# A change to a kernel

A Trainium2 kernel in raw Bass. Each change is traced through the code before it is run; then its result is given, and at the end why.

## The inputs

From the reference program:

~~~python
kernel_name = 'mk_adj_preln_d2_adj_r2_905e27'
~~~

The reference program's inputs, by name, type and shape:

~~~text
x: float32 [3327, 256]
adj: float32 [3327, 3327]
L0_gnn_W: float32 [256, 256]
L0_gnn_b: float32 [256]
L1_gnn_W1: float32 [256, 64]
L1_gnn_W2: float32 [64, 64]
L1_gnn_W3: float32 [256, 64]
L1_gnn_U1: float32 [2, 256, 256]
L1_gnn_U2: float32 [2, 256, 256]
L1_gnn_U3: float32 [2, 256, 256]
L1_gnn_gamma: float32 [256]
L1_gnn_beta: float32 [256]
~~~

## The kernel

This version passes the check below. Parts that the changes do not touch are left out, as marked.

~~~python
import math
import concourse.bass as bass
from concourse.bass import OrderedEngineSet
from concourse import mybir
from contextlib import ExitStack
FP32 = mybir.dt.float32
BF16 = mybir.dt.bfloat16
FP16 = mybir.dt.float16
I32 = mybir.dt.int32
ALU = mybir.AluOpType
ACT = mybir.ActivationFunctionType
AX = mybir.AxisListType
P = 128
N = 3327
D = 256
DA = 64
DC = D // P
NT = (N + P - 1) // P
NP = NT * P
TAIL = N - (NT - 1) * P
HALF = NP // 2
# ... lines 22 to 24 left out
BITS = float(1 << 23)
FIRST_T = (0.67657238, 1.78427799)
FIRST_MEAN = (-0.63995741, -0.94682075)
TOP_BITS = 15
TOP = float(1 << TOP_BITS)
FIRST = tuple(c + TOP_BITS * (1.0 - f) for c, f in zip((24.513, -121.681), FIRST_T))
MEAN_LEAST = -30.0
EVALS_SCALAR = (2, 2)
AIM = (12.8, 10.37)
# ... lines 34 to 36 left out
GUARD = 0.25
SETTLED = 33.0
CEILING = 1.0001 * TOP
# ... lines 40 to 43 left out
MOST = max(PICKS)
TAKE = 3.0e38
MARGIN = 10.0
# ... lines 47 to 59 left out
LOGIT_CHUNKS = [(c, min(CHUNK, HALF_N - c)) for c in range(0, HALF_N, CHUNK)]
NL = len(LOGIT_CHUNKS)
LOGITS_EARLY = list(range(min(2, NL)))
LOGITS_LATE = list(range(min(2, NL), NL))
# ... lines 64 to 67 left out
TEAMS = [(k, min(TEAM, NT - k)) for k in range(0, NT, TEAM)]
NTEAM = len(TEAMS)
# ... lines 70 to 73 left out
def graph_layers(nc, x, adj, w0, b0, w1, w2, w3, u1, u2, u3, gamma, beta, out):
    ctx = ExitStack()
    with ctx:
        def sb(name, shape, dt=FP32):
            return ctx.enter_context(nc.sbuf_tensor(name, shape, dt))
        def sem(name):
            return ctx.enter_context(nc.semaphore(name))
# ... lines 81 to 92 left out
        expo_all = sb("expo", [P, 2, NP])
        expo = [expo_all[:, b, :] for b in range(2)]
# ... lines 95 to 104 left out
        sieve = probs_t[:, HALF:NP]
# ... lines 106 to 136 left out
        x1_homes = [(home.rearrange("p (t d) -> p t d", t=n), n) for home, n in (
            (expo[0][:, 0:13 * D], 13), (k_all[:, 1, 0:6 * D], 6), (k_all[:, 0, 2 * D:6 * D], 4), (late_home[:, 0:3 * D], 3))]
# ... lines 139 to 150 left out
        maxes = sb("maxes", [P, NL])
        below_max_all = sb("below_max", [P, 2, 2])
        neg_max = [below_max_all[:, b, 0:1] for b in range(2)]
        neg_least = [below_max_all[:, b, 1:2] for b in range(2)]
# ... lines 155 to 161 stand in the diff
        kept_inv_all = sb("kept_inv", [P, 2])
        kept_inv = [kept_inv_all[:, b:b + 1] for b in range(2)]
        found = sb("found", [P, 2, 8])
        tried = [[found[:, b, 2 * r:2 * r + 1] for r in range(2)] for b in range(2)]
        minus_under = [[found[:, b, 2 * r + 1:2 * r + 2] for r in range(2)] for b in range(2)]
        total = [found[:, b, 4:5] for b in range(2)]
        target = [found[:, b, 5:6] for b in range(2)]
        slack = [found[:, b, 6:7] for b in range(2)]
        last_cut = [found[:, b, 7:8] for b in range(2)]
        acts = sb("acts", [P, 8])
        cells = sb("cells", [P, 8])
        first = acts[:, 0:1]
        bias = acts[:, 1:2]
        signs = acts[:, 2:3]
        lack = acts[:, 3:4]
        neg_count = acts[:, 4:5]
# ... lines 178 to 181 left out
        mine = sb("mine", [P, 16])
        lead = sb("lead", [P, 2, 16])
# ... lines 184 to 188 left out
        points = [mine[:, 2 * r:2 * r + 2] for r in range(2)]
        point = points[0]
        cuts = [mine[:, 7:8], mine[:, 0:1]]
        my_total = mine[:, 4:5]
        my_target = mine[:, 5:6]
        my_slack = mine[:, 6:7]
        goal = mine[:, 3:4]
        bracket = mine[:, 8:12]
        goal_by_side = mine[:, 12:16]
        ends_t = sb("ends_t", [P, 4])
        ends_c = sb("ends_c", [P, 4])
# ... lines 200 to 206 stand in the diff
        k_other = cells[:, 2:3]
        spare = stats[:, :, :].rearrange("p t e -> p (t e)")
        rest = sb("rest", [P, BEST])
        sorted_e = sb("sorted_e", [P, MOST])
        prefix = sb("prefix", [P, MOST + 1])
        mass = prefix[:, 0:1]
        row_powers = sb("row_powers", [P, 2])
        power = row_powers[:, 0:1]
        below = row_powers[:, 1:2]
        ranks = sb("ranks", [P, 8])
        lists = [sieve[:, HALF - 3 * MOST:HALF], scraps[:, N - N % 4 - 12 * MOST:N - N % 4].bitcast(FP32)]
# ... lines 218 to 221 left out
        top8 = sorted_e[:, 0:8]
        csum = prefix[:, 0:9]
        keep8 = sorted_e[:, 8:16]
# ... lines 225 to 243 left out
        x_in = [sem(f"x_in_{g}") for g in range(NTEAM)]
# ... lines 245 to 267 left out
        low_second = sem("low_second")
# ... lines 269 to 284 left out
        keys_out = sem("keys_out")
        team_stored = [sem(f"team_stored_{b}") for b in range(2)]
        queries_out = sem("queries_out")
# ... lines 288 to 293 left out
        proj_out = sem("proj_out")
        first_turned = sem("first_turned")
# ... lines 296 to 301 stand in the diff
        hi_made = sem("hi_made")
        lo_made = sem("lo_made")
# ... lines 304 to 352 left out
        V, A, G, T = nc.vector, nc.scalar, nc.gpsimd, nc.tensor
# ... lines 354 to 379 left out
        def convolve_all(eng, convolve):
            convolve(at(0, 0), at(0, 1), first=True)
            with eng.Fori(0, NT // 4) as i:
                for j in range(1, 5):
                    convolve(at(i, j), at(i, j + 1))
        def is_last(t):
            return isinstance(t, int) and t == NT - 1
        def tile3(buf, t):
            return buf[:, t, :] if isinstance(t, int) else buf[:, bass.ds(t, 1), :].rearrange("p a d -> p (a d)")
        def tile4(buf, t, part):
# ... lines 390 to 395 stand in the diff
            return ap.rearrange("p a b -> p (a b)")
        block = ctx.enter_context(nc.Block())
        @block.sync
        def _(sp):
            def spread(v):
                return v.rearrange("(a n) -> a n", a=1).broadcast_to([P, D])
# ... lines 402 to 406 left out
            sp.dma_start(xcur[0:TAIL, NT - 1, :], x[(NT - 1) * P:N, :]).then_inc(x_in[NTEAM - 1], DMA)
# ... lines 408 to 420 left out
            with sp.Fori(0, NT // 4) as i:
# ... lines 422 to 425 left out
            def load_q(s, m, b):
# ... lines 427 to 433 stand in the diff
                        load_q(0, 0, b)
                sp.wait_ge(queries_out, g + 1)
# ... lines 436 to 441 left out
            for b in range(2):
                sp.wait_ge(team_stored[b], DMA * stores_of(NTEAM + (NTEAM + b) % 2))
            for b in range(2):
                sp.dma_start(flat(s_tile[b][:, :, :]), s_dram[tile_of(0, b)]).then_inc(s_in[0][b], DMA)
            for t in range(2, 4):
                sp.wait_ge(logits_ready[0], (t - 1) * NL)
# ... lines 448 to 455 left out
            for t in range(NT):
# ... lines 457 to 460 left out
                if t + 4 < NT:
                    sp.wait_ge(logits_ready[0], (t + 3) * NL)
# ... lines 463 to 469 left out
                if t == NT - 2:
                    sp.wait_ge(logits_ready[0], NT * NL)
# ... lines 472 to 488 left out
            def load_first_result():
                sp.wait_ge(logits_ready[1], NT * NL)
# ... lines 491 to 496 left out
            def load(t, m, b):
                if is_last(t):
                    load_first_result()
                if not (isinstance(t, int) and t >= NT - 2):
                    sp.wait_ge(logits_ready[1], (t + 1) * NL)
# ... lines 502 to 513 left out
            sp.dma_start(out[(NT - 1) * P:N, :], y_all[0:TAIL, NT - 1, :]).then_inc(out_done, DMA)
            sp.wait_ge(out_done, DMA * 3)
        @block.gpsimd
        def _(pool):
# ... lines 518 to 545 left out
            def load_adj(t, m, b):
                pool.wait_ge(adj_flipped, (t - 1) * NA + 8)
                pool.wait_ge(col_added, t + 1)
                if is_last(t):
                    G.memset(natural[b][:, :], 0.0)
                    pool.drain()
                    pool.dma_start(natural[b][0:TAIL, 0:N], adj[(NT - 1) * P:N, :]).then_inc(nat_in[b], DMA)
                else:
                    pool.dma_start(natural[b][:, 0:N], adj[bass.ds(t * P, P), :]).then_inc(nat_in[b], DMA)
            pool.wait_ge(x_in[NTEAM - 2], DMA)
# ... lines 556 to 567 left out
            for g, (t0, n) in enumerate(TEAMS):
                pool.wait_ge(high_second, g + 1)
                for t in range(t0, t0 + n):
                    last = G.tensor_tensor(parts[:, t, D:2 * D], xcur[:, t, :], parts[:, t, 0:D], ALU.subtract)
                last.then_inc(low_second, 1)
            pool.wait_ge(x1_stored, DMA * NTEAM)
            def diffused_low(t, m, b):
                pool.wait_ge(fb_ready[0], t + 2)
                G.tensor_tensor(tile4(both, tile_of(m, b), 1), xfb[:, :], tile4(both, tile_of(m, b), 0), ALU.subtract).then_inc(lo_ready[0], 1)
            def probs_low(t):
                for c in range(NP // LO_CHUNK):
# ... lines 579 to 583 left out
                    last = G.tensor_tensor(natural_lo[:, cols], window[:, cols], natural_hi[:, cols], ALU.subtract)
                last.then_inc(lo_made, 1)
            def add_x(t, m, b):
                pool.wait_ge(y_out[0], t + 2)
# ... lines 588 to 598 stand in the diff
                    diffused_low(t, m, b)
                if not (isinstance(t, int) and t >= NT - 2):
                    few(t + 2, b)
                if not (isinstance(t, int) and t == 0):
# ... lines 603 to 608 left out
            def twice(two):
                return two.rearrange("p (a d) -> p a d", a=1).broadcast_to([P, 2, 2])
            def pairs(four):
                return four.rearrange("p (a d) -> p a d", a=2)
            def first_bracket(t, m, b):
                pool.wait_ge(expo_ready[1], t + 1)
                ends, whole = lead[:, b, 8:12], found[:, b, 4:5]
                G.tensor_tensor(aims[:, :], found[:, b, 1:4:2], found[:, b, 6:7].broadcast_to([P, 2]), ALU.add)
# ... lines 617 to 648 left out
                G.tensor_scalar(lead[:, b, 12:16], sides[:, :], lead[:, b, 3:4], None, ALU.mult).then_inc(lead_ready, 1)
# ... lines 650 to 664 left out
        def _(act):
# ... lines 666 to 670 left out
            for g, (t0, n) in enumerate(TEAMS):
# ... lines 672 to 677 left out
                A.activation(parts[:, t0:t0 + n, 0:D], x1_all[:, t0:t0 + n, :], ACT.Copy).then_inc(high_first, 1)
            def move_flipped(tile, g):
# ... lines 680 to 684 left out
                A.activation(flat(s_buf[q][:, k0:k0 + n, :]), flip_ps[1][:, :].bitcast(BF16)[:, 0:n * P], ACT.Copy).then_inc(adj_moved_s, 1)
            def turned_out(t):
                act.wait_ge(conv_turned, t + 1)
                A.activation(flat(xt[:, :, :]), pv_ps[:, 0:D], ACT.Copy).then_inc(conv_turned_out, 1)
            def multiplied_weights():
                act.wait_ge(w1_flipped, 1)
                A.activation(w1_turned, pv_ps[0:DA, 0:D], ACT.Copy).then_inc(w1_moved, 1)
# ... lines 692 to 695 left out
            def convolve(tile, after, first=False):
# ... lines 697 to 704 left out
                A.activation(row_n[:, bass.ds(t, 1)], conv_ps[b][:, D:D + 1], ACT.Copy).then_inc(conv_out, 1)
# ... lines 706 to 713 left out
            def query_key(t, m, b):
# ... lines 715 to 718 left out
                A.activation(q_stage[q_rows, :], flip_ps[1][q_rows, 0:P], ACT.Copy).then_inc(qk_out, 1)
# ... lines 720 to 727 left out
            def queries(g):
                t0, n = TEAMS[g]
                act.wait_ge(projected, g + 1)
                if len(by_half(t0, n)) > 1:
                    act.wait_ge(keys_out, g + 1)
                if g >= 2:
                    act.wait_ge(team_stored[g % 2], DMA * stores_of(g))
                for h, k0, k1 in by_half(t0, n):
                    rows, cols = slice(DA * (1 - h), DA * (2 - h)), slice((k0 - t0) * P, (k1 - t0) * P)
                    last = A.activation(q_team[g % 2][rows, cols], flip_ps[g % 2][rows, cols], ACT.Copy)
                last.then_inc(queries_out, 1)
            def turned_x(g):
                n = TEAMS[g][1]
                act.wait_ge(first_turned, g + 1)
                A.activation(turned_team[g % 2][:, 0:n * D], lg[g % 2][:, 0:n * D], ACT.Copy).then_inc(first_x, 1)
            deviation(0)
            for g, (t0, n) in enumerate(TEAMS):
# ... lines 745 to 747 left out
                for t in range(t0, t0 + n):
                    A.activation(xcur[:, t, :], x1_all[:, t, :], ACT.Relu, scale=rstd[:, t:t + 1], bias=mean[:, t:t + 1]).then_inc(
# ... lines 750 to 753 left out
                A.activation(parts[:, t0:t0 + n, 0:D], xcur[:, t0:t0 + n, :], ACT.Copy).then_inc(high_second, 1)
                if g >= 2:
                    queries(g - 2)
            turned_x(NTEAM - 1)
            queries(NTEAM - 2)
            queries(NTEAM - 1)
            act.wait_ge(x1_stored, DMA * NTEAM)
            for s in range(2):
                act.drain()
                r0, r1 = DA * s, DA * (s + 1)
                def exponentials(t, b):
                    act.wait_ge(logits_copied[s], t + 1)
                    A.activation(expo[b][:, 0:N], expo[b][:, 0:N], ACT.Exp, bias=neg_max[b],
                                 accum_out=total[b])
                    A.activation(centre[:, :], expo[b][:, N:N + 1], ACT.Relu, bias=neg_least[b])
                    act.drain()
                    A.activation(first[:, :], total[b].bitcast(I32), ACT.Copy, scale=FIRST_T[s], bias=(FIRST[s] + FIRST_MEAN[s] * MEAN_LEAST) * BITS)
# ... lines 771 to 790 stand in the diff
                    last = A.activation(minus_under[b][r], neg_count[:, :], ACT.Identity, scale=tried[b][r], bias=lack[:, :])
                    if s == 1 and r == 1:
                        last.then_inc(expo_ready[1], 1)
                        return
                    act.drain()
                    power, by, after = (POWER, last_bias, last_cut[b]) if r == 1 else (SCALAR_POWER[s], bias, tried[b][1])
                    A.activation(step_by[:, :], minus_under[b][r].bitcast(I32), ACT.Identity, scale=-power, bias=by[:, :])
                    act.drain()
# ... lines 799 to 804 stand in the diff
                    act.wait_ge(fb_turned[s], t + 1)
                    if s == 0:
                        act.wait_ge(lo_ready[0], t + 1)
                    A.activation(xfb[:, 0:D], s_ps[:, 0:D], ACT.Copy, scale=row_inv[:, bass.ds(tile_of(m, b), 1)])
                    last = A.activation(xfb[:, D:2 * D], s_ps[:, 0:D] if s == 0 else s_ps[:, D:2 * D], ACT.Copy,
                                        scale=col_inv[:, bass.ds(tile_of(m, b), 1)])
                    if s == 0:
                        act.drain()
                        last = A.activation(tile4(both, tile_of(m, b), 0), xfb[:, :], ACT.Copy)
                    last.then_inc(fb_ready[s], 1)
                def high_part(t):
                    act.wait_ge(probs_ready[0], t + 1)
                    act.wait_ge(hi_turned, t * DMA + DMA)
                    for h in range(2):
                        cols = slice(h * HALF, (h + 1) * HALF)
                        A.activation(natural_hi[:, cols], window[:, cols], ACT.Copy).then_inc(hi_made, 1)
                def attended(t, m, b):
                    act.wait_ge(pv_done[0], t + 1)
                    act.wait_ge(xa_stored[0][b], DMA * (m + 1))
                    A.activation(ht[b][:, :], kept_ps[0][:, 0:D], ACT.Copy, scale=kept_inv[b]).then_inc(xa_ready[0], 1)
# ... lines 825 to 827 left out
                def turned_out(t):
                    act.wait_ge(x_turned[0], t + 1)
                    A.activation(flat(xfbt[:, :, :]), flip_ps[1][:, :], ACT.Copy)
                    A.activation(flat(xt[:, :, :]), pv_ps[:, D:2 * D], ACT.Copy).then_inc(x_t_ready[0], 1)
                def result_out(t):
                    act.wait_ge(y_done[0], t + 2)
                    act.wait_ge(y_stored[0], t * DMA + DMA)
                    A.activation(y_tile[:, :], pv_ps[:, 0:D], ACT.Copy).then_inc(y_out[0], 1)
# ... lines 836 to 867 left out
                def step(t, m, b):
                    more = not (isinstance(t, int) and t >= NT - 2)
                    for g, (k0, n) in enumerate(P_GROUPS):
                        act.wait_ge(p_flipped, t * NG + g + 2)
                        A.activation(probs_t[:, k0 * P:(k0 + n) * P], flip_ps[g % 2][:, 0:n * P], ACT.Copy).then_inc(p_moved, 1)
# ... lines 873 to 879 left out
                    A.activation(ht[b][:, :], pv_ps[:, 0:D], ACT.Copy, scale=kept_inv[b]).then_inc(xa_ready[1], 1)
                    if more:
                        refine(b, 1)
# ... lines 883 to 885 left out
                    A.activation(flat(xfbt[:, :, :]), flip_ps[1][:, :], ACT.Copy)
                    A.activation(flat(xt[:, :, :]), pv_ps[:, D:2 * D], ACT.Copy).then_inc(x_t_ready[1], 1)
                    if not is_last(t):
# ... lines 889 to 891 left out
                    A.activation(y, pv_ps[:, 0:D], ACT.Copy, accum_out=y_sum[:, :]).then_inc(y_out[1], 1)
                    act.drain()
                    A.activation(mean[:, column], y_sum[:, :], ACT.Copy, scale=-1.0 / D)
                    act.drain()
                    A.activation(turned[:, 0:D], y, ACT.Square, bias=mean[:, column], accum_out=var[:, column]).then_inc(y_moments, 1)
# ... lines 897 to 903 stand in the diff
                    first_end(NT - 1, NT // 2 - 1, 1)
# ... lines 905 to 909 left out
        def _(pe):
# ... lines 911 to 989 left out
            for g, (t0, n) in enumerate(TEAMS):
                if g + 1 < NTEAM:
                    turn_x(g + 1)
                pe.wait_ge(first_x, g + 1)
                if g >= 2:
                    pe.wait_ge(keys_out, g - 1)
                    pe.wait_ge(queries_out, g - 1)
                for h, k0, k1 in by_half(t0, n):
                    for c in range(DC):
                        last = T.matmul(flip_ps[g % 2][:, (k0 - t0) * P:(k1 - t0) * P], flat(wqk[:, c, 1 - h:3 - h, :]),
# ... lines 1000 to 1007 stand in the diff
                    pe.wait_ge(q_in[1][0], DMA * 2)
                    pe.wait_ge(qk_out, NT - 1)
                    for c in chunks:
                        c0, w = LOGIT_CHUNKS[c]
                        pe.wait_ge(logits_used[0], NT * NL + 2)
                        pe.wait_ge(logits_used[1], c + 1)
                        for h in range(2):
                            last = T.matmul(lg[c % 2][:, h * CHUNK:h * CHUNK + w], q_tile[0][DA * h:DA * (h + 1), :],
                                            k_all[DA * h:DA * (h + 1), 1, c0:c0 + w], start=True, stop=True)
                        last.then_inc(logits_ready[1], 1)
                def logits(t, b, uses, chunks):
                    pe.wait_ge(q_in[s][b], DMA * 2 * uses)
                    for c in chunks:
                        c0, w = LOGIT_CHUNKS[c]
                        pe.wait_ge(logits_used[s], t * NL + c + 1)
                        for h in range(2):
                            last = T.matmul(lg[c % 2][:, h * CHUNK:h * CHUNK + w], q_tile[b][DA * h:DA * (h + 1), :],
                                            k_all[DA * h:DA * (h + 1), s, c0:c0 + w], start=True, stop=True)
                        last.then_inc(logits_ready[s], 1)
# ... lines 1027 to 1085 left out
                def step(t, m, b):
# ... lines 1087 to 1090 left out
                    for g, (k0, n) in enumerate(P_GROUPS):
# ... lines 1092 to 1097 left out
                        if more and g in LATE_AFTER:
                            logits(t + 2, b, m + 2, [LOGITS_LATE[LATE_AFTER.index(g)]])
# ... lines 1100 to 1109 left out
                    if is_last(t):
                        turn_kept(t, b)
                    else:
                        diffuse(t + 1, 1 - b, m + 1 + b, kept=(t, b))
                    pe.wait_ge(x_t_ready[1], t + 1)
# ... lines 1115 to 1124 stand in the diff
                    pe.wait_ge(xa_in, DMA)
                pe.wait_ge(u_in[s], DMA * 3)
                if s == 0:
                    logits(2, 0, 2, LOGITS_EARLY + LOGITS_LATE)
                    logits(3, 1, 2, LOGITS_EARLY)
                    with pe.Fori(0, NT // 2 - 2) as i:
# ... lines 1131 to 1138 left out
        def _(dve):
# ... lines 1140 to 1160 left out
            def input_moments(g):
                dve.wait_ge(x_in[g], DMA * (2 if g == NTEAM - 1 else 1))
# ... lines 1163 to 1243 left out
            def keys(g):
                t0, n = TEAMS[g]
                dve.wait_ge(projected, g + 1)
                for h, k0, k1 in by_half(t0, n):
                    rows = slice(DA * h, DA * (h + 1))
                    last = V.tensor_scalar(k_all[rows, 0, (k0 - HALF_T * h) * P:(k1 - HALF_T * h) * P],
                                           flip_ps[g % 2][rows, (k0 - t0) * P:(k1 - t0) * P], 1.0, None, ALU.mult, ALU.add,
                                           accum_out=rest[rows, g:g + 1])
                last.then_inc(keys_out, 1)
# ... lines 1253 to 1269 left out
            def exps(b, c0, c1):
                if isinstance(b, int):
                    return expo_all[:, b, c0:c1]
                return expo_all[:, bass.ds(b, 1), c0:c1].rearrange("p a n -> p (a n)")
# ... lines 1274 to 1284 left out
            def found_of(b, c0, c1):
                if isinstance(b, int):
                    return found[:, b, c0:c1]
                return found[:, bass.ds(b, 1), c0:c1].rearrange("p a n -> p (a n)")
            def lead_of(b):
                if isinstance(b, int):
                    return lead[:, b, :]
                return lead[:, bass.ds(b, 1), :].rearrange("p a n -> p (a n)")
            for s in range(2):
                def copy_logits(t, b, chunks):
                    for c in chunks:
                        c0, w = LOGIT_CHUNKS[c]
                        dve.wait_ge(logits_ready[s], t * NL + c + 1)
                        V.tensor_scalar(exps_of_halves(b, c0, c0 + w),
                                             lg[c % 2][:, :].rearrange("p (h n) -> p h n", h=2)[:, :, 0:w], 1.0, None, ALU.mult, ALU.max,
                                             accum_out=maxes[:, c:c + 1]).then_inc(logits_used[s], 1)
                    if NL - 1 not in chunks:
                        return
                    dve.drain()
                    V.tensor_reduce(out=top[:, :], in_=maxes[:, :], axis=AX.X, op=ALU.max)
                    dve.drain()
# ... lines 1306 to 1342 stand in the diff
                        V.tensor_tensor(flags, flags, real_row[:, :], ALU.mult)
                        dve.drain()
# ... lines 1345 to 1353 left out
                    V.tensor_reduce(out=odd_n[:, :], in_=odd4[:, 0:4], axis=AX.X, op=ALU.max)
                    dve.drain()
# ... lines 1356 to 1362 stand in the diff
                    dve.drain()
                    V.tensor_reduce(out=least[:, :], in_=pick[:, :], axis=AX.X, op=ALU.add)
                    dve.drain()
                    V.scalar_tensor_tensor(out=pick[:, :], in0=keep8[:, :], scalar=-1.0, in1=pick[:, :],
                                           op0=ALU.add, op1=ALU.add)
                    V.tensor_tensor(mass, mass, least[:, :], ALU.add)
# ... lines 1369 to 1375 stand in the diff
                way = -(-N // ways) if s == 1 else -(-HALF // (ways // 2))
                best = spare[:, 0:ways * 8]
                eighths = best.rearrange("p (w e) -> p w e", e=8)[:, :, 7]
                others = rest[:, 0:ways * 8]
                past, taken, junk = [lists[s][:, k * MOST:k * MOST + picks] for k in range(3)]
# ... lines 1381 to 1387 stand in the diff
                                V.tensor_tensor(under[:, :], sieved[:, 0:1], sieved[:, 1:2], ALU.add)
                            for w in range(ways // 2):
# ... lines 1390 to 1401 stand in the diff
                        dve.drain()
                    V.max(out=sorted_e[:, 0:8], in_=best)
                    dve.drain()
                    left_over = best
                    for c in range(0, picks - 8, 8):
                        V.match_replace(out=others, in_to_replace=sorted_e[:, c:c + 8], in_values=left_over, imm_value=-1.0)
                        dve.drain()
                        left_over = others
                        V.max(out=sorted_e[:, c + 8:c + 16], in_=others)
# ... lines 1411 to 1418 stand in the diff
                                           op0=ALU.mult, op1=ALU.max, accum_out=below[:, :])
                    V.scalar_tensor_tensor(out=astray[:, :], in0=past[:, 0:1], scalar=1.0, in1=past[:, picks - 1:picks],
                                           op0=ALU.add, op1=ALU.subtract)
                    dve.drain()
                    V.tensor_scalar(junk, taken, below[:, :], 0.0, ALU.is_equal, ALU.add, accum_out=tied[:, :])
                    V.tensor_scalar(rest[:, 0:ways], eighths, below[:, :], 0.0,
                                    ALU.is_gt, ALU.add, accum_out=crowded[:, :])
                    dve.drain()
                def flag(ties):
# ... lines 1428 to 1430 left out
                    V.tensor_scalar(equal, ranks[:, :], tied, below[:, :], ALU.is_lt, ALU.mult)
# ... lines 1432 to 1434 left out
                def take_ties(b):
                    if isinstance(b, int):
                        V.match_replace(out=window[:, 0:N], in_to_replace=equal, in_values=exps(b, 0, N), imm_value=TAKE)
                    else:
                        with dve.If(b < 1):
                            V.match_replace(out=window[:, 0:N], in_to_replace=equal, in_values=exps(0, 0, N), imm_value=TAKE)
                        with dve.Else():
                            V.match_replace(out=window[:, 0:N], in_to_replace=equal, in_values=exps(1, 0, N), imm_value=TAKE)
                        dve.end_ifs()
                    dve.drain()
                def take_above(b, ties, c0, c1):
                    V.scalar_tensor_tensor(out=window[:, c0:c1], in0=window[:, c0:c1] if ties else exps(b, c0, c1),
                                           scalar=below[:, :], in1=exps(b, c0, c1), op0=ALU.is_gt, op1=ALU.mult)
# ... lines 1448 to 1456 stand in the diff
                    V.tensor_scalar(which[:, 1:2], past[:, 0:1], 0.0, None, ALU.is_gt)
                    dve.drain()
# ... lines 1459 to 1504 stand in the diff
                        take_ties(b)
                    else:
                        dve.wait_ge(lo_turned, t * DMA + DMA)
                        take_above(b, False, 0, N // 2)
                    sum_kept()
                    dve.wait_ge(flags_in[s], DMA * (t + 1))
                    V.tensor_reduce(out=odd_n[:, :], in_=flags_row[s][0:1, 0:TAIL if is_last(t) else P], axis=AX.X, op=ALU.max)
                    dve.drain()
                    take_above(b, s == 1, 0 if s == 1 else N // 2, N)
                    left = dve.alloc_register(nc.get_next_instruction_name() + "_left")
                    dve.reg_load(left, odd_n[0:1, 0:1])
                    with dve.If(dve.snap(left) < 1):
                        dve.nop()
                    with dve.Else():
                        dve.drain()
                        V.memset(tries, TRIES)
                        if s == 0:
                            V.tensor_tensor(astray[:, :], astray[:, :], tied, ALU.subtract)
# ... lines 1523 to 1543 left out
                        take_above(b, True, 0, N)
                        dve.drain()
                        dve.reg_load(left, odd_n[0:1, 0:1])
                        with dve.While(left):
# ... lines 1548 to 1557 stand in the diff
                            with dve.While(left):
                                V.max(out=top8[:, :], in_=window[:, 0:N])
# ... lines 1560 to 1563 left out
                            V.scalar_tensor_tensor(out=window[:, 0:N], in0=window[:, 0:N], scalar=0.0, in1=exps(b, 0, N),
                                                   op0=ALU.max, op1=ALU.subtract, accum_out=kept[:, :])
# ... lines 1566 to 1570 left out
                    if not (isinstance(t, int) and t >= NT - 2):
                        copy_logits(t + 2, b, LOGITS_EARLY)
                if s == 0:
                    V.tensor_reduce(out=k_sums[:, :], in_=rest[:, 0:NTEAM], axis=AX.X, op=ALU.add)
                else:
                    dve.wait_ge(qk_out, NT - 1)
                    V.tensor_reduce(out=under[:, :], in_=k_all[:, 1, 0:HALF_N - P], axis=AX.X, op=ALU.add)
                    copy_logits(0, 0, range(NL - 1))
# ... lines 1579 to 1581 left out
                    V.tensor_tensor(k_sums[:, :], k_sums[:, :], under[:, :], ALU.add)
# ... lines 1583 to 1586 left out
                dve.drain()
                V.tensor_scalar(k_all[DA:P, s, HALF_N - 1:HALF_N], k_sums[DA:P, :], k_other[DA:P, :], 1.0 / N, ALU.add,
# ... lines 1589 to 1598 stand in the diff
            dve.wait_ge(y_moments, NT - 1)
            V.tensor_scalar(rstd[:, 0:NT - 1], var[:, 0:NT - 1], 1.0 / D, EPS, ALU.mult, ALU.add).then_inc(var_ready, 1)
# ... lines 1601 to 1640 left out
~~~

## The check

Each version is built for the chip and then run in the instruction-level simulator with its race detector on. The run must end, and the outputs must be finite and agree with the reference within bounds. A version can fail by a data race, a semaphore race, a deadlock, NaN or inf, wrong values, a read of memory that it has not written, or a refusal by the build. The simulator fills memory that was never written with NaN and refuses most reads of bytes that still belong to an earlier tile.

## Change 1, to the kernel above

~~~diff
--- before.py
+++ after.py
@@ -155,7 +155,7 @@
         row_scalars = sb("row_scalars", [P, 8])
         offsets = row_scalars[:, 0:2]
         centre = row_scalars[:, 2:3]
-        whole_row = row_scalars[:, 3:4]
+        whole_row = [row_scalars[:, 3:4], row_scalars[:, 7:8]]
         astray = row_scalars[:, 4:5]
         ceiling = row_scalars[:, 5:6]
         count_cap = row_scalars[:, 6:7]
@@ -200,7 +200,9 @@
         sides = sb("sides", [P, 4])
         which = sb("which", [P, 8], I32)
         reach = sb("reach", [P, 2])
-        weight = sb("weight", [P, 1])
+        weight = sb("weight", [P, 2])
+        lower_count = weight[:, 1:2]
+        weight = weight[:, 0:1]
         under = sb("under", [P, 1])
         settled = sb("settled", [P, 1], I32)
         k_sums = cells[:, 1:2]
@@ -296,6 +298,8 @@
         logits_ready = [sem(f"logits_ready_{n}") for n in range(2)]
         logits_copied = [sem(f"logits_copied_{n}") for n in range(2)]
         cut_ready = sem("cut_ready")
+        tried_ready = sem("tried_ready")
+        counted = sem("counted")
         expo_ready = [sem(f"expo_ready_{n}") for n in range(2)]
         probs_ready = [sem(f"probs_ready_{n}") for n in range(2)]
         p_moved = sem("p_moved")
@@ -390,6 +394,8 @@
             if isinstance(t, int):
                 return buf[:, t, part, :]
             return buf[:, bass.ds(t, 1), part:part + 1, :].rearrange("p a q d -> p (a q d)")
+        def sampled(s, r):
+            return 2 if s == 0 and r == 0 else 1
         def dram_tile(buf, t):
             return buf[t] if isinstance(t, int) else buf[bass.ds(t, 1)].rearrange("a p n -> (a p) n")
         def flat(ap):
@@ -427,7 +433,7 @@
                 for h in range(2):
                     sp.dma_start(q_tile[b][DA * h:DA * (h + 1), :], dram_tile(q_dram[s], tile_of(m, b))).then_inc(q_in[s][b], DMA)
             for g, (t0, n) in enumerate(TEAMS):
-                if g == NTEAM - 1:
+                if g == NTEAM - 2:
                     for b in range(2):
                         sp.wait_ge(team_stored[b], DMA * stores_of(g + (g + b) % 2))
                     for b in range(2):
@@ -588,11 +594,11 @@
                 G.tensor_tensor(y_tile[:, :], y_tile[:, :], tile3(xcur, tile_of(m, b)), ALU.add).then_inc(x_added, 1)
             def few(t, b):
                 pool.wait_ge(expo_ready[0], t + 1)
-                G.tensor_tensor(whole_row[:, :], last_cut[b], count_cap[:, :], ALU.mult)
+                G.tensor_tensor(whole_row[b], last_cut[b], count_cap[:, :], ALU.mult)
                 pool.drain()
-                G.tensor_scalar(whole_row[:, :], whole_row[:, :], target[b], None, ALU.is_ge)
+                G.tensor_scalar(whole_row[b], whole_row[b], target[b], None, ALU.is_ge)
                 pool.drain()
-                G.tensor_scalar(last_cut[b], whole_row[:, :], CEILING, last_cut[b], ALU.mult, ALU.max).then_inc(cut_ready, 1)
+                G.tensor_scalar(last_cut[b], whole_row[b], CEILING, last_cut[b], ALU.mult, ALU.max).then_inc(cut_ready, 1)
             def low_parts(t, m, b):
                 probs_low(t)
                 if not (isinstance(t, int) and t == 0):
@@ -771,20 +777,28 @@
                     A.activation(slack[b], total[b], ACT.Copy, scale=1.0 - NUCLEUS)
                     A.activation(target[b], total[b], ACT.Copy, scale=NUCLEUS)
                     act.drain()
-                    A.activation(tried[b][0].bitcast(I32), centre[:, :], ACT.Identity, scale=FIRST_MEAN[s] * BITS,
-                                 bias=first[:, :])
+                    last = A.activation(tried[b][0].bitcast(I32), centre[:, :], ACT.Identity, scale=FIRST_MEAN[s] * BITS,
+                                        bias=first[:, :])
+                    if isinstance(t, int) and t == 0:
+                        last.then_inc(tried_ready, 1)
                     A.activation(bias[:, :], slack[b].bitcast(I32), ACT.Copy, scale=SCALAR_POWER[s],
                                  bias=SCALAR_POWER[s] * ((SCALAR_AIM[s] - (1 - s)) * BITS - 256.0 * BITS))
                     act.drain()
-                def refine(b, r):
-                    every = 2 if s == 0 and r == 0 else 1
+                def refine(b, r, halved=False):
+                    every = sampled(s, r)
                     seen, sample = unused[s][:, 0:-(-N // every)], expo[b][:, 0:N:every]
-                    A.activation(seen, sample, ACT.Sign, scale=-1.0, bias=tried[b][r], accum_out=signs[:, :])
+                    if not halved:
+                        A.activation(seen, sample, ACT.Sign, scale=-1.0, bias=tried[b][r], accum_out=signs[:, :])
                     if s == 0 and r == 1:
                         A.activation(goal_at[:, :], tried[b][1], ACT.Identity, scale=AIM[0] + GUARD, bias=slack[b])
                     act.drain()
                     A.activation(seen, sample, ACT.Relu, scale=-1.0, bias=tried[b][r], accum_out=lack[:, :])
-                    A.activation(neg_count[:, :], signs[:, :], ACT.Copy, scale=-0.5, bias=-(-(-N // every)) / 2.0 - GUARD / every)
+                    if halved:
+                        act.wait_ge(counted, 2 * s + r + 1)
+                        A.activation(neg_count[:, :], lower_count, ACT.Copy, scale=-1.0, bias=-GUARD / every)
+                    else:
+                        A.activation(neg_count[:, :], signs[:, :], ACT.Copy, scale=-0.5,
+                                     bias=-(-(-N // every)) / 2.0 - GUARD / every)
                     if s == 0 and r == 1:
                         A.activation(last_bias[:, :], goal_at.bitcast(I32), ACT.Copy, scale=POWER, bias=-POWER * 256.0 * BITS)
                     act.drain()
@@ -799,6 +813,8 @@
                     last = A.activation(after.bitcast(I32), tried[b][r].bitcast(I32), ACT.Identity, bias=step_by[:, :])
                     if r == 1:
                         last.then_inc(expo_ready[0], 1)
+                    elif halved:
+                        last.then_inc(tried_ready, 1)
                     act.drain()
                 def diffused(t, m, b):
                     act.wait_ge(s_done[s], t + 3)
@@ -897,7 +913,7 @@
                 for t in range(2):
                     exponentials(t, t)
                     for r in range(EVALS_SCALAR[s]):
-                        refine(t, r)
+                        refine(t, r, halved=(t == 0))
                 diffused(0, 0, 0)
                 if s == 0:
                     skewed_loop(act, first_step)
@@ -1000,8 +1016,6 @@
                                         turned_team[g % 2][:, (c * n + k0 - t0) * P:(c * n + k1 - t0) * P],
                                         start=(c == 0), stop=(c == DC - 1))
                 last.then_inc(projected, 1)
-            pe.wait_ge(queries_out, NTEAM)
-            pe.wait_ge(low_second, NTEAM)
             for s in range(2):
                 r0, r1 = DA * s, DA * (s + 1)
                 def next_logits(chunks):
@@ -1115,10 +1129,17 @@
                     pe.wait_ge(y_loaded[1], DMA * (t + 1))
                     T.matmul(pv_ps[:, 0:D], ident[:, :], y_in[:, :], start=True, stop=False)
                     products(t, True)
+                if s == 0:
+                    for c in range(NL - 1):
+                        pe.wait_ge(keys_out, NTEAM - 2 + c)
+                        logits(0, 0, 1, [c])
                 pe.wait_ge(k_mean, s + 1)
                 for t in range(2):
-                    logits(t, t, 1, [NL - 1] if s == 1 and t == 0 else LOGITS_EARLY + LOGITS_LATE)
-                if s == 1:
+                    logits(t, t, 1, [NL - 1] if t == 0 else LOGITS_EARLY + LOGITS_LATE)
+                if s == 0:
+                    pe.wait_ge(queries_out, NTEAM)
+                    pe.wait_ge(low_second, NTEAM)
+                else:
                     pe.wait_ge(lo_ready[0], NT + 1)
                 diffuse(0, 0, 1)
                 if s == 1:
@@ -1306,37 +1327,38 @@
                     V.tensor_tensor(below_max(b), offsets[:, :], top.broadcast_to([P, 2]), ALU.subtract).then_inc(
                         logits_copied[s], 1)
                 picks = PICKS[s]
-                cut = cuts[s]
+                rows = [(found, lead)[s][:, b, :] for b in range(2)]
+                cuts = [row[:, 7:8] if s == 0 else row[:, 0:1] for row in rows]
                 dump = (unread, terms)[s]
                 def mass_under(b, out):
-                    V.scalar_tensor_tensor(out=out, in0=exps(b, 0, N), scalar=cut, in1=exps(b, 0, N),
+                    V.scalar_tensor_tensor(out=out, in0=exps(b, 0, N), scalar=cuts[b], in1=exps(b, 0, N),
                                            op0=ALU.is_lt, op1=ALU.mult, accum_out=under[:, :])
-                def replace_ends(r):
-                    V.copy_predicated(bracket[:, :].rearrange("p (a d) -> p a d", a=2),
+                def replace_ends(b, r):
+                    V.copy_predicated(rows[b][:, 8:12].rearrange("p (a d) -> p a d", a=2),
                                       which[:, 4 * r:4 * r + 4].rearrange("p (a d) -> p a d", a=2),
-                                      points[r].rearrange("p (a d) -> p a d", a=1).broadcast_to([P, 2, 2]))
+                                      rows[b][:, 2 * r:2 * r + 2].rearrange("p (a d) -> p a d", a=1).broadcast_to([P, 2, 2]))
                     dve.drain()
                 def evaluate(b):
                     mass_under(b, terms)
                     dve.drain()
-                    V.tensor_tensor(point[:, 1:2], under[:, :], goal, ALU.subtract)
-                    V.scalar_tensor_tensor(out=which[:, 0:4], in0=sides[:, :], scalar=under[:, :], in1=goal_by_side,
+                    V.tensor_tensor(rows[b][:, 1:2], under[:, :], rows[b][:, 3:4], ALU.subtract)
+                    V.scalar_tensor_tensor(out=which[:, 0:4], in0=sides[:, :], scalar=under[:, :], in1=rows[b][:, 12:16],
                                            op0=ALU.mult, op1=ALU.is_gt)
                     dve.drain()
-                    replace_ends(0)
-                    V.tensor_tensor(reach[:, :], bracket[:, 2:4], bracket[:, 0:2], ALU.subtract)
-                    V.scalar_tensor_tensor(out=under[:, :], in0=bracket[:, 2:3], scalar=AIM[s], in1=bracket[:, 1:2],
+                    replace_ends(b, 0)
+                    V.tensor_tensor(reach[:, :], rows[b][:, 10:12], rows[b][:, 8:10], ALU.subtract)
+                    V.scalar_tensor_tensor(out=under[:, :], in0=rows[b][:, 10:11], scalar=AIM[s], in1=rows[b][:, 9:10],
                                            op0=ALU.mult, op1=ALU.add)
                     dve.drain()
                     V.reciprocal(weight[:, :], reach[:, 1:2])
-                    V.tensor_tensor(reach[:, 0:1], reach[:, 0:1], bracket[:, 3:4], ALU.mult)
-                    V.scalar_tensor_tensor(out=settled[:, :], in0=bracket[:, 0:1], scalar=SETTLED, in1=under[:, :],
+                    V.tensor_tensor(reach[:, 0:1], reach[:, 0:1], rows[b][:, 11:12], ALU.mult)
+                    V.scalar_tensor_tensor(out=settled[:, :], in0=rows[b][:, 8:9], scalar=SETTLED, in1=under[:, :],
                                            op0=ALU.mult, op1=ALU.is_ge)
                     dve.drain()
-                    V.scalar_tensor_tensor(out=cut, in0=weight[:, :], scalar=reach[:, 0:1], in1=bracket[:, 0:1],
+                    V.scalar_tensor_tensor(out=cuts[b], in0=weight[:, :], scalar=reach[:, 0:1], in1=rows[b][:, 8:9],
                                            op0=ALU.mult, op1=ALU.add)
                     dve.drain()
-                    V.copy_predicated(cut, settled[:, :], bracket[:, 2:3])
+                    V.copy_predicated(cuts[b], settled[:, :], rows[b][:, 10:11])
                     dve.drain()
                 def find_odd(flags, t):
                     if is_last(t):
@@ -1356,7 +1378,7 @@
                 def keep_flags(b):
                     V.tensor_tensor_scan(csum[:, 1:9], top8[:, :], top8[:, :], mass, ALU.add, ALU.max)
                     dve.drain()
-                    V.tensor_scalar(keep8[:, :], csum[:, 0:8], my_target, None, ALU.is_lt)
+                    V.tensor_scalar(keep8[:, :], csum[:, 0:8], rows[b][:, 5:6], None, ALU.is_lt)
                     dve.drain()
                 def take_picked(b, t):
                     V.tensor_tensor(pick[:, :], top8[:, :], keep8[:, :], ALU.mult)
@@ -1369,7 +1391,7 @@
                     dve.drain()
                     V.match_replace(out=window[:, :], in_to_replace=pick[:, :], in_values=window[:, :],
                                     imm_value=-1.0)
-                    V.tensor_tensor(below[:, :], mass, my_target, ALU.is_lt)
+                    V.tensor_tensor(below[:, :], mass, rows[b][:, 5:6], ALU.is_lt)
                     dve.drain()
                     find_odd(below[:, :], t)
                 ways = WAYS[s]
@@ -1381,7 +1403,7 @@
                 def rank(b):
                     if s == 0:
                         for h, (c0, c1) in enumerate(((0, HALF), (HALF, N))):
-                            V.scalar_tensor_tensor(out=sieve[:, 0:c1 - c0], in0=exps(b, c0, c1), scalar=cut, in1=exps(b, c0, c1),
+                            V.scalar_tensor_tensor(out=sieve[:, 0:c1 - c0], in0=exps(b, c0, c1), scalar=cuts[b], in1=exps(b, c0, c1),
                                                    op0=ALU.is_lt, op1=ALU.mult, accum_out=sieved[:, h:h + 1])
                             dve.drain()
                             if h == 1:
@@ -1390,12 +1412,12 @@
                                 at_w = h * (ways // 2) + w
                                 V.max(out=best[:, at_w * 8:(at_w + 1) * 8], in_=sieve[:, w * way:min((w + 1) * way, c1 - c0)])
                             dve.drain()
-                        V.scalar_tensor_tensor(out=mass, in0=under[:, :], scalar=-1.0, in1=my_total, op0=ALU.mult,
+                        V.scalar_tensor_tensor(out=mass, in0=under[:, :], scalar=-1.0, in1=rows[b][:, 4:5], op0=ALU.mult,
                                                op1=ALU.add)
                     else:
                         mass_under(b, window[:, 0:N])
                         dve.drain()
-                        V.scalar_tensor_tensor(out=mass, in0=under[:, :], scalar=-1.0, in1=my_total, op0=ALU.mult,
+                        V.scalar_tensor_tensor(out=mass, in0=under[:, :], scalar=-1.0, in1=rows[b][:, 4:5], op0=ALU.mult,
                                                op1=ALU.add)
                         for w in range(ways):
                             V.max(out=best[:, w * 8:(w + 1) * 8], in_=window[:, w * way:min((w + 1) * way, N)])
@@ -1411,8 +1433,8 @@
                         dve.drain()
                     V.tensor_tensor_scan(prefix[:, 1:picks + 1], sorted_e[:, 0:picks], sorted_e[:, 0:picks], mass, ALU.add, ALU.max)
                     dve.drain()
-                    V.tensor_scalar(past, prefix[:, 0:picks], my_target, None, ALU.is_ge)
-                    V.scalar_tensor_tensor(out=taken, in0=prefix[:, 0:picks], scalar=my_target, in1=sorted_e[:, 0:picks],
+                    V.tensor_scalar(past, prefix[:, 0:picks], rows[b][:, 5:6], None, ALU.is_ge)
+                    V.scalar_tensor_tensor(out=taken, in0=prefix[:, 0:picks], scalar=rows[b][:, 5:6], in1=sorted_e[:, 0:picks],
                                            op0=ALU.is_lt, op1=ALU.mult, accum_out=taken_sum[:, :])
                     dve.drain()
                     V.tensor_tensor_reduce(out=junk, in0=past, in1=sorted_e[:, 0:picks], scale=1.0, scalar=0.0,
@@ -1448,9 +1470,9 @@
                 def sum_kept():
                     V.tensor_tensor(kept[:, :], taken_sum[:, :], mass, ALU.add)
                 def move_cut(b):
-                    V.tensor_scalar(cut, cut, CEILING, None, ALU.min)
-                    dve.drain()
-                    V.tensor_scalar(weight[:, :], cut, MARGIN, my_slack, ALU.mult, ALU.add)
+                    V.tensor_scalar(cuts[b], cuts[b], CEILING, None, ALU.min)
+                    dve.drain()
+                    V.tensor_scalar(weight[:, :], cuts[b], MARGIN, rows[b][:, 6:7], ALU.mult, ALU.add)
                     V.tensor_scalar(under[:, :], under[:, :], 1e-30, None, ALU.max)
                     V.tensor_reduce(out=reach[:, 0:1], in_=eighths, axis=AX.X, op=ALU.max)
                     V.tensor_scalar(which[:, 0:1], crowded, 0.0, None, ALU.is_gt)
@@ -1459,46 +1481,38 @@
                     V.reciprocal(under[:, :], under[:, :])
                     V.tensor_scalar(reach[:, 0:1], reach[:, 0:1], sorted_e[:, picks - 1:picks], OVER, ALU.max, ALU.mult)
                     dve.drain()
-                    V.tensor_scalar(reach[:, 1:2], weight[:, :], under[:, :], cut, ALU.mult, ALU.mult)
+                    V.tensor_scalar(reach[:, 1:2], weight[:, :], under[:, :], cuts[b], ALU.mult, ALU.mult)
                     dve.drain()
                     V.tensor_scalar(reach[:, 1:2], reach[:, 1:2], CEILING, None, ALU.min)
-                    V.copy_predicated(cut, which[:, 0:1], reach[:, 0:1])
-                    dve.drain()
-                    V.copy_predicated(cut, which[:, 1:2], reach[:, 1:2])
+                    V.copy_predicated(cuts[b], which[:, 0:1], reach[:, 0:1])
+                    dve.drain()
+                    V.copy_predicated(cuts[b], which[:, 1:2], reach[:, 1:2])
                     dve.drain()
                 def climb(b):
                     for grow in CLIMB:
                         mass_under(b, dump)
                         dve.drain()
-                        V.tensor_scalar(weight[:, :], under[:, :], my_slack, grow - 1.0, ALU.is_le, ALU.mult)
+                        V.tensor_scalar(weight[:, :], under[:, :], rows[b][:, 6:7], grow - 1.0, ALU.is_le, ALU.mult)
                         dve.drain()
-                        V.scalar_tensor_tensor(out=cut, in0=weight[:, :], scalar=cut, in1=cut, op0=ALU.mult,
+                        V.scalar_tensor_tensor(out=cuts[b], in0=weight[:, :], scalar=cuts[b], in1=cuts[b], op0=ALU.mult,
                                                op1=ALU.add)
                         dve.drain()
                     mass_under(b, dump)
                     dve.drain()
-                    V.tensor_scalar(settled[:, :], under[:, :], my_slack, None, ALU.is_le)
-                    dve.drain()
-                    V.copy_predicated(cut, settled[:, :], ceiling[:, :])
+                    V.tensor_scalar(settled[:, :], under[:, :], rows[b][:, 6:7], None, ALU.is_le)
+                    dve.drain()
+                    V.copy_predicated(cuts[b], settled[:, :], ceiling[:, :])
                     dve.drain()
                 def step(t, m, b):
-                    other = 1 - b if isinstance(b, int) else dve.snap(b * -1 + 1)
+                    other = 1 - b
+                    if not is_last(t):
+                        copy_logits(t + 1, other, LOGITS_LATE)
                     if s == 0:
                         dve.wait_ge(cut_ready, t + 1)
-                        V.tensor_copy(mine[:, 4:8], found_of(b, 4, 8))
                     else:
                         dve.wait_ge(lead_ready, t + 1)
-                        V.tensor_copy(mine[:, :], lead_of(b))
-                    dve.drain()
-                    if s == 1:
-                        if not is_last(t):
-                            copy_logits(t + 1, other, LOGITS_LATE)
-                    if s == 1:
                         evaluate(b)
                         dve.wait_ge(p_flipped, t * NG + 1)
-                    else:
-                        if not is_last(t):
-                            copy_logits(t + 1, other, LOGITS_LATE)
                     rank(b)
                     flag(s == 1).then_inc(flags_ready[s], 1)
                     if s == 1:
@@ -1548,10 +1562,10 @@
                             climb(b)
                             mass_under(b, window[:, 0:N])
                             dve.drain()
-                            V.scalar_tensor_tensor(out=mass, in0=under[:, :], scalar=-1.0, in1=my_total, op0=ALU.mult,
+                            V.scalar_tensor_tensor(out=mass, in0=under[:, :], scalar=-1.0, in1=rows[b][:, 4:5], op0=ALU.mult,
                                                    op1=ALU.add)
                             dve.drain()
-                            V.tensor_tensor(below[:, :], mass, my_target, ALU.is_lt)
+                            V.tensor_tensor(below[:, :], mass, rows[b][:, 5:6], ALU.is_lt)
                             dve.drain()
                             find_odd(below[:, :], t)
                             dve.reg_load(left, odd_n[0:1, 0:1])
@@ -1589,10 +1603,15 @@
                                 ALU.mult).then_inc(k_mean, 1)
                 copy_logits(0, 0, [NL - 1] if s == 1 else LOGITS_EARLY + LOGITS_LATE)
                 copy_logits(1, 1, LOGITS_EARLY)
+                for r in range(EVALS_SCALAR[s]):
+                    every = sampled(s, r)
+                    dve.wait_ge(tried_ready, 2 * s + r + 1)
+                    V.tensor_scalar(dump[:, 0:-(-N // every)], expo[0][:, 0:N:every], tried[0][r], None, ALU.is_lt, ALU.add,
+                                    accum_out=lower_count).then_inc(counted, 1)
                 if s == 1:
                     dve.wait_ge(lo_turned, DMA * (NT + 1))
                 with nc.Fori(0, NT // 2 - 1, engines=OrderedEngineSet([dve.engine]), head_slot={dve.engine: 0}) as i:
-                    with dve.Fori(0, 2) as b:
+                    for b in range(2):
                         step(i * 2 + b, i, b)
                 for b in range(2):
                     step(NT - 2 + b, NT // 2 - 1, b)
~~~

### Trace

1. Hunks in order.
- `whole_row` becomes columns 3 and 7 of `row_scalars` [P, 8].
- `weight` grows to [P, 2]; `lower_count` is column 1.
- New semaphores `tried_ready`, `counted`.
- Helper `sampled(s, r)`: 2 for s=0, r=0, else 1.
- SP: the early `load_q(0, 0, b)` moves from g = NTEAM-1 to g = NTEAM-2; touches `team_stored`, `q_dram[0]`, `q_tile`, `q_in[0]`.
- Pool `few`: uses `whole_row[b]`.
- ACT `exponentials`: increments `tried_ready` at the static t = 0.
- ACT `refine`: `halved` skips Sign, waits on `counted`, reads `lower_count`, increments `tried_ready` after r = 0.
- ACT prologue: `halved=(t == 0)`.
- PE: waits on `queries_out` and `low_second` leave the front of the s loop.
- PE: for s = 0, chunks 0..NL-2 of tile 0 are issued early into `lg[c % 2]` behind `keys_out`; the two waits return after the logits.
- DVE: `mine` and its views give way to `rows[b]` (`found` for s = 0, `lead` for s = 1); the copies into `mine` and their drain go; `copy_logits(t + 1, ...)` goes first in `step`.
- DVE prologue: a counting `tensor_scalar` into `dump` and `lower_count`.
- The inner `dve.Fori(0, 2)` becomes a Python loop.

2. Numbers. NT = 26, HALF = 1664, HALF_N − P is used as a key range, so a half holds 13 tiles. `x1_homes`, TEAM and CHUNK lines are partly left out. The early loop waits `keys_out >= NTEAM - 2 + c`, which has only NTEAM increments, so it ends only if NL − 1 ≤ 3. `lg` holds two halves of CHUNK columns, a matmul output fits one bank (512 fp32), so NL ≥ 4; the value itself is left out. With CHUNK = 512 and 1664 columns, NL = 4, waits are NTEAM−2, NTEAM−1, NTEAM, all reachable.

3. SP load. At g = NTEAM−2 the waits are `stores_of(g + (g + b) % 2)`, that is NTEAM−2 for one buffer and NTEAM−1 for the other. Can it wait on a store SP has not issued? Stores for teams below NTEAM−2 are issued already. `stores_of(k)` as used by ACT (`team_stored[g % 2] >= DMA * stores_of(g)` before rewriting `q_team[g % 2]`) counts earlier teams of the same parity: for k = NTEAM−1 these end at NTEAM−3. No cycle. Tiles 0 and 13 belong to teams 0 and 3, whose stores are covered.

4. Do early logits read keys not yet written? Chunk c reads `k_all[DA*h.., 0, c0:c0+w]` for both halves. With TEAM = 4 (a [P, 512] `flip_ps` team; the line is left out), NTEAM = 7, half 1 holds tiles 13..25. Chunk 0 needs tiles 13..16, team 4, `keys_out >= 5`; chunk 1 tiles 17..20, team 5, 6; chunk 2 tiles 21..24, team 6, 7. These equal NTEAM−2+c. The last chunk follows `k_mean`. `k_all[:, 0, 2D:6D]` doubles as an x1 home, but `load_first_result` fills it only behind `logits_ready[1] >= NT * NL`.

5. `lg` reuse. `turned_x(g)` on ACT reads `lg[g % 2]` and increments `first_x`; PE waits `first_x >= g + 1` in every trip, so NTEAM by the last. All ACT reads of `lg` precede the early matmuls, without `queries_out`. Chunk c waits `logits_used[0] >= c + 1`; the unchanged wait `logits_used[0] >= NT*NL + 2` implies a preload of 2, so chunks 0, 1 pass and chunk 2 waits on the DVE copy of chunk 0.

6. Deadlock? PE: chunk 2 needs DVE's `copy_logits(0, 0, ...)`, which for s = 0 comes after `then_inc(k_mean, 1)`. Does `k_mean` need PE? Printed lines show `tensor_reduce` of `rest` into `k_sums`, then lines 1579–1581 and 1583–1586 left out, then `k_other`. For s = 1 the passing order is PE `next_logits` interleaved with DVE copies before `k_mean`. For s = 0, if `k_other` came through a PE instruction it would stand before `pe.wait_ge(k_mean, s + 1)`; the diff context shows none there, only the end of `step`. PE owes DVE nothing, so chunk 2 is released.

7. Removed `low_second` wait. Pool's `low_second` work reads `xcur` and `parts` and writes `parts`. DVE `copy_logits` writes `expo[0]`, the home of 13 x1 tiles, now possibly earlier. ACT's reads of `x1_all` precede `high_second`, `turned_x(NTEAM - 1)`, hence `first_x` and the PE logits. The x1 store to DRAM (`x1_stored`) also reads x1; whether DVE waits on it is in left-out lines, and neither removed wait was on that semaphore. `diffuse(0, 0, 1)`, the reader of the low parts, keeps both waits.

8. `tried_ready`/`counted`. s = 0: ACT increments to 1 after `tried[0][0]`; DVE counts, `counted` = 1; ACT r = 0 waits 1, writes `tried[0][1]`, `tried_ready` = 2; DVE waits 2, `counted` = 2. s = 1 gives 3, 4. Each has one incrementer in lockstep. DVE's r = 1 write to `lower_count` waits `tried_ready` = 2, raised after ACT's read and two drains. DVE's read of `expo[0]` follows the drains after Exp. DVE's `copy_logits(1, 1, EARLY)` precedes the wait and needs only PE. `exponentials(0)` at s = 1 precedes any need on DVE's later work. Value: −0.5·(below − above) − n/2 would be −below count, matching `scale=-1.0` on `lower_count` up to ties.

9. Is `dump` the same memory as `unused[s]`, which ACT's Relu writes concurrently? `dump` is `(unread, terms)[s]`; the definitions of `unread`, `terms` and `unused` are left out. In steady state `climb` writes `dump` while ACT refines into `unused`, suggesting disjoint bytes; for s = 1 the write to `terms` stands before `dve.wait_ge(lo_turned, DMA * (NT + 1))`. `evaluate` writes `terms` after that wait. If `terms` overlaps a buffer that wait guards, this races; the printed lines do not show it.

10. `rows[b]` for s = 0. DVE now reads `found[:, b, 4:8]` through all of step t instead of a copy. ACT overwrites it in `exponentials(t + 2)`, behind `logits_copied >= t + 3`, raised in the late copy at the head of step t+1. That increment follows drains inside `copy_logits`, so all step-t reads and `move_cut` writes are complete. Pool's `few(t + 2)` follows `expo_ready`. `lower_count` shares no column with `weight`.

11. s = 1: Pool's `first_bracket(t + 2)` writes `lead[:, b]` after `expo_ready[1] >= t + 3`, itself after `logits_copied`, closing the same way. The read follows `lead_ready >= t + 1`. Moving `copy_logits` before the waits: it writes `expo[other]` late chunks, as before free once step t−1 ended; the early chunks were already written there without the wait. `whole_row[b]` alternation separates consecutive `few` calls.

12. Unrolled b: static indices, `take_ties` takes its static branch; each step allocates one register `left`. The `tensor_scalar` with None as second scalar, `ALU.add` and `accum_out` has the same form as in `keys`.

13. Weighing. No printed line yields a certain fault. The riskiest new accesses are the early matmuls into `lg`, closed by `pe.wait_ge(first_x, g + 1)` and `pe.wait_ge(keys_out, NTEAM - 2 + c)`, and the `dump` write, whose aliasing is unseen. A pass is forecast, with a data race the likeliest alternative.

Verdict before the run: it passes the check (chance of passing: 62 in 100).

### Result

The version passed the check. It also gave the right result on a Trainium2 chip.

## Why change 1 passed

A near version failed with a data race:

~~~text
RaceCondition: Single-core race (core 0)
WRITE(row_scalars) without proper synchronization with prior op READ(row_scalars) which is Pool instruction #125, but this WRITE is only synchronized with Pool instructions through #124.
Prior Instruction I-737 :  PL TensorScalarPtr out=[dt.float32@found_set+7:[[16, 128], [1, 1]]] in=[dt.float32@row_scalars_set+3:[[8, 128], [1, 1]], 32771.2768, dt.float32@found_set+7:[[16, 128], [1, 1]]] op0=AluOpType.mult reverse0=False op1=AluOpType.max reverse1=False apply_transpose=False is_tensor_scalar_addr=False is_scalar_tensor_tensor=False is_tensor_tensor_scan=False negate_second_output=False  update:S[cut_ready]++1
[cut]
~~~

From that version to this one:

~~~diff
--- before.py
+++ after.py
@@ -156,5 +156,5 @@
         offsets = row_scalars[:, 0:2]
         centre = row_scalars[:, 2:3]
-        whole_row = row_scalars[:, 3:4]
+        whole_row = [row_scalars[:, 3:4], row_scalars[:, 7:8]]
         astray = row_scalars[:, 4:5]
         ceiling = row_scalars[:, 5:6]
@@ -595,9 +595,9 @@
             def few(t, b):
                 pool.wait_ge(expo_ready[0], t + 1)
-                G.tensor_tensor(whole_row[:, :], last_cut[b], count_cap[:, :], ALU.mult)
+                G.tensor_tensor(whole_row[b], last_cut[b], count_cap[:, :], ALU.mult)
                 pool.drain()
-                G.tensor_scalar(whole_row[:, :], whole_row[:, :], target[b], None, ALU.is_ge)
+                G.tensor_scalar(whole_row[b], whole_row[b], target[b], None, ALU.is_ge)
                 pool.drain()
-                G.tensor_scalar(last_cut[b], whole_row[:, :], CEILING, last_cut[b], ALU.mult, ALU.max).then_inc(cut_ready, 1)
+                G.tensor_scalar(last_cut[b], whole_row[b], CEILING, last_cut[b], ALU.mult, ALU.max).then_inc(cut_ready, 1)
             def low_parts(t, m, b):
                 probs_low(t)
~~~

The weakest place was `whole_row` in Pool's `few`. Its last `tensor_scalar` reads `whole_row`, and no drain follows in `few`. The `tensor_tensor` of `few(1)`, called straight after `few(0)`, writes it behind only `expo_ready[0]`.

In the earlier kernel a chain protected the single column. Step t on DVE waited `cut_ready >= t + 1` and only then ran `copy_logits(t + 1, other, LOGITS_LATE)`. That raised `logits_copied` to t + 2, which released `exponentials(t + 1)`, then `expo_ready[0]`, then `few(t + 1)`. The change moves the copy ahead of the `cut_ready` wait, so `few(1)` no longer follows the end of `few(0)`.

`whole_row = [row_scalars[:, 3:4], row_scalars[:, 7:8]]` repairs this. A column returns only at `few(t + 2)`. That call needs `logits_copied` at t + 3, raised in step t + 1, after step t's `cut_ready` wait.

The near version kept one column. I-737 is that last read: `row_scalars_set+3`, 32771.2768 = 1.0001 × 32768 = `CEILING`, output `last_cut[0]`, `cut_ready`++. The write is cut from the message; in the printed lines only `few` writes column 3, and its first write after that read is the next call's `tensor_tensor`.

The rule comes from the message: for two compute instructions like these on Pool, a write after a read needs a wait or drain even on the same engine. The Trainium skill's GPSIMD Engine Reference likewise says completion does not hold back the next Pool instruction. The near version on a chip: not run.

The trace in hindsight. Step 8 miscounts: three drains, not two, stand between ACT's read of `lower_count` and the increment of `tried_ready` to 2; its conclusion holds. The deciding sentence is the last one of step 11, on the `whole_row[b]` alternation. It did not show that moving `copy_logits` ahead of the `cut_ready` wait broke the old ordering, nor what orders `few(t + 2)` on the same column. Step 13 named the early `lg` matmuls and the `dump` write as riskiest, not this access.

Steps 2 to 7 and 9 rested on left-out lines or guesses: `CHUNK`, `HALF_N`, `stores_of`, `TEAM`, the preload of `logits_used`, the source of `k_other`, the `x1_stored` wait, and the bytes of `dump`. The pass settles these for the checker: no deadlock at `k_mean`, and no race reported on `dump`, `terms` or `expo[0]`.

To carry over. When work that raises a semaphore is moved ahead of a wait, list every ordering that ran through that wait, including reuse of a scratch column by consecutive calls on another engine. Each such reuse then needs a drain, a wait, or alternating columns with a chain that can be traced to the next use of the same column.
